# A change to a kernel

A Trainium2 kernel in raw Bass. Each change is traced through the code before it is run; then its result is given, and at the end why.

## The inputs

The reference program's inputs, by name, type and shape:

~~~text
x: float32 [50000, 128]
src: int32 [25000]
dst: int32 [25000]
edge_attr_128: float32 [25000, 128]
edge_type_1001: int32 [25000]
edge_weight: float32 [25000]
L0_gnn_W_self: float32 [2, 128, 128]
L0_gnn_b_self: float32 [2, 128]
L0_gnn_W_neigh: float32 [2, 128, 128]
L0_gnn_b_neigh: float32 [2, 128]
L0_gnn_layer_bias: float32 [2, 128]
L0_gnn_W_agg: float32 [128, 128]
L0_gnn_b_agg: float32 [128]
L1_gnn_W_lin: float32 [128, 128]
L1_gnn_b_lin: float32 [128]
L1_gnn_W_msg: float32 [128, 128]
L1_gnn_b_msg: float32 [128]
L1_gnn_W_upd: float32 [256, 128]
L1_gnn_b_upd: float32 [128]
L2_gnn_W1: float32 [256, 256]
L2_gnn_b1: float32 [256]
L2_gnn_ln_g: float32 [256]
L2_gnn_ln_b: float32 [256]
L2_gnn_W2: float32 [256, 128]
L2_gnn_b2: float32 [128]
L3_gnn_rel_emb: float32 [1001, 128]
L3_gnn_W1: float32 [128, 128]
L3_gnn_W2: float32 [128, 128]
L3_gnn_ln1_g: float32 [128]
L3_gnn_ln1_b: float32 [128]
L3_gnn_ln2_g: float32 [128]
L3_gnn_ln2_b: float32 [128]
~~~

## The kernel

This version passes the check below. Parts that the changes do not touch are left out, as marked.

~~~python
from contextlib import ExitStack
import concourse.bass as bass
from concourse import mybir
F32 = mybir.dt.float32
F16 = mybir.dt.float16
BF16 = mybir.dt.bfloat16
I32 = mybir.dt.int32
U16 = mybir.dt.uint16
ALU = mybir.AluOpType
ACT = mybir.ActivationFunctionType
AX_X = mybir.AxisListType.X
PE_ENGINE = mybir.EngineType.PE
# ... lines 13 to 19 left out
HID = 256
K = 4
ROWS = K * P
GROUPS = -(-N // ROWS)
LAST_NODES = (N - (GROUPS - 1) * ROWS) // K
XROWS = GROUPS * ROWS
# ... lines 26 to 48 left out
def pipeline(engine, n, unroll, stages, tail=1):
    ahead = min(item[1] for item in stages if item)
    stages = [item and (item[0], item[1] - ahead) for item in stages]
    lag_max = max(item[1] for item in stages if item)
    body = 2 * unroll
    first = -(-(lag_max + 4) // body) * body
    end = (n - tail) // body * body
    def step(j, u):
        for item in stages:
            if item is SETTLE:
                engine.drain()
                continue
            stage, lag = item
            slot = (u - lag) % unroll
            q = j + (u - lag - slot) // unroll
            i = q * unroll + slot
            if not isinstance(i, int) or 0 <= i < n:
                stage(i, q, slot)
    for t in range(first):
        step(t // unroll, t % unroll)
    with engine.Fori(first // body, end // body) as j:
        for u in range(body):
            step(2 * j + u // unroll, u % unroll)
    for t in range(end, n + lag_max):
        step(t // unroll, t % unroll)
def later(i, behind):
    return not isinstance(i, int) or i >= behind
def program(nc, t, out):
    ctx = ExitStack()
    with ctx:
# ... lines 79 to 84 left out
        x1_d, xa_d, xc_d, x5_d = (dram(f"nodes_{n}", (XROWS, D)) for n in ("l0", "a", "c", "l3"))
        sum_d = {n: dram(f"sums_{n}", (GROUPS * P, ROWS)) for n in ("l0a", "l0b", "l1", "l2", "l3a", "l3b")}
# ... lines 87 to 242 left out
        sums = node("sums", [P, 8, ROWS])
# ... lines 244 to 248 left out
        sums2 = node("sums2", [P, 4, ROWS])
        loaded_to = node.at
        xT = node("xT", [P, 4, ROWS])
        nT = node("nT", [P, 4, ROWS])
        res = node("res", [P, 4, K, D])
        xout = node("xout", [P, 4, K, D])
# ... lines 255 to 260 left out
        xb = node("xb", [P, 8, K, D])
        xbT = node("xbT", [P, 2, ROWS])
        res_b = node("res_b", [P, 4, K, D])
        hid = node("hid", [P, 4, K, HID])
# ... lines 265 to 318 left out
        WINDOWS = {"l0a": ("dst", SRC, t["x"], "weight"), "l0b": ("dst", SRC, x1_d, "weight"),
                   "l1": ("src", DST, xa_d, "plain"),
                   "l3a": ("dst", SRC, xc_d, "rel"), "l3b": ("dst", SRC, x5_d, "rel")}
# ... lines 322 to 334 left out
        PHASES = ("d0", "d1", "d2", "d3a", "d3b")
        def node_totals(phase):
            front, late_a, late_b = {"d0": (3, 0, 0), "d1": (3, 1, 0), "d2": (4, 1, 0),
                                     "d3a": (2, 1, 0), "d3b": (2, 1, 1)}[phase]
            used = {"d0": "tx xT add iv nT mm below act",
                    "d1": "root0 tx xT add iv nT mm act x2 y res var rstd norm",
                    "d2": "root0 tx xT nT mm res var rstd xb txb xbT hm hc hst root1 hrs hn th hT ob o res2 o2 root2 rstd2 norm",
                    "d3a": "root0 iv nT mm var rstd unit scaled norm act",
                    "d3b": "root0 root2 iv nT mm var rstd unit scaled shifted res2 o2 rstd2 norm"}[phase].split()
# ... lines 344 to 346 left out
            for slot in range(4):
                n = 16 * len(range(slot, GROUPS, 4))
                made[f"ra{slot}"] = late_a * n
# ... lines 350 to 371 left out
        FEEDS = {"d0": "l0a", "d1": "l0b", "d2": "l1", "d3a": "l3a", "d3b": "l3b"}
# ... lines 373 to 426 left out
        def _(sp):
# ... lines 428 to 476 left out
            def nodes(phase, front, front_free, late, ready, dest, lag):
                s = node_s[phase]
                sp.wait_ge(*edge_s[FEEDS[phase]]["step"](BUFFERS[FEEDS[phase]].free_below(loaded_to)))
                def fetch_rows(buf, table):
                    def fetch(i, slot, semaphore):
                        p = LAST_NODES if table.shape[0] == N and isinstance(i, int) and i == GROUPS - 1 else P
                        sp.dma_start(buf[0:p, slot, :, :], table[bass.ds(i * ROWS, p * K), :].rearrange("(p k) d -> p k d", k=K))\
                          .then_inc(semaphore, 16)
                    return fetch
                def fetch_block(buf, table, count):
                    def fetch(i, slot, semaphore):
                        sp.dma_start(buf[0:count, slot, :], table[bass.ds(i * count, count), :]).then_inc(semaphore, 16)
                    return fetch
                def fetch_row_to_all(buf, table):
                    def fetch(i, slot, semaphore):
                        sp.dma_start(buf[:, slot, :], table[bass.ds(i, 1), :].rearrange("a n -> (a n)").partition_broadcast(P))\
                          .then_inc(semaphore, 16)
                    return fetch
                KINDS = {"all": fetch_row_to_all, "rows": fetch_rows, "sums": lambda buf, table: fetch_block(buf, table, P),
                         "inv": lambda buf, table: fetch_block(buf, table, 3), "link": lambda buf, table: fetch_block(buf, table, 3 * K)}
                def load(i, q, slot):
                    if later(i, 8):
                        for f in front_free:
                            held(*s[f](i - 7))
                    if isinstance(i, int) and i < 8:
                        sums_stored(sp, phase, i)
                    elif isinstance(i, int) and i == 8:
                        sums_stored(sp, phase)
                    for kind, buf, table in front:
                        KINDS[kind](buf, table)(i, slot, s[f"in{slot}"].sem)
                def late_load(kind, buf, table, name, free):
                    def stage(i, q, slot):
                        if later(i, 4):
                            held(*s[free](i - 3))
                        KINDS[kind](buf, table)(i, slot % 4, s[f"{name}{slot % 4}"].sem)
                    return stage
                def store(i, q, slot):
                    held(*s[ready](i + 1))
                    p = LAST_NODES if dest is out and isinstance(i, int) and i == GROUPS - 1 else P
                    sp.dma_start(dest[bass.ds(i * ROWS, p * K), :].rearrange("(p k) d -> p k d", k=K),
                                 xout[0:p, slot % 4, :, :]).then_inc(s[f"st{slot % 4}"].sem, 16)
                pipeline(sp, GROUPS, 8, [(load, 0)] + [(late_load(*item[:-1]), item[-1]) for item in late] + [(store, lag)])
                stores_done(sp, phase)
                stage_end(sp)
            edges("l0a", 1)
            nodes("d0", [("rows", xin, t["x"]), ("sums", sums, sum_d["l0a"]), ("inv", inv3, inv_d["l0"])], ["tx", "nT"], [],
                  "act", x1_d, 9)
            edges("l0b", 2)
            nodes("d1", [("rows", xin, x1_d), ("sums", sums, sum_d["l0b"]), ("inv", inv3, inv_d["l0"])], ["tx", "nT"],
# ... lines 526 to 532 stand in the diff
            edges("l3b", 5)
            nodes("d3b", [("sums", sums, sum_d["l3b"]), ("inv", inv3, inv_d["l3"])], ["nT"],
                  [("rows", xin, x5_d, "ra", "mm", 1), ("rows", xres, xc_d, "rb", "shifted", 5)], "norm", out, 13)
        @block.gpsimd
        def _(pool):
            def held(semaphore, value):
                pool.wait_ge(semaphore, value)
                pool.sem_inc(pool_step, 1)
            pool.memset(ident[:, :], 0.0)
            pool.memset(neg_half[:, :], -0.5)
            pool.memset(pos_half[:, :], 0.5)
            pool.memset(below_p[:, :], 0.0)
            pool.memset(upto_p[:, :], 0.0)
            pool.drain().then_inc(s_const, 1)
            pool.wait_ge(s_const, 1)
            pool.affine_select(out=ident[:, :], in_=ident[:, :], compare_op=ALU.not_equal, fill=1.0, base=0,
                               pattern=[[-1, P]], channel_multiplier=1)
            pool.affine_select(out=below_p[:, :], in_=below_p[:, :], compare_op=ALU.is_ge, fill=1.0, base=0,
                               pattern=[[-1, P]], channel_multiplier=1)
            pool.affine_select(out=upto_p[:, :], in_=upto_p[:, :], compare_op=ALU.is_gt, fill=1.0, base=0,
                               pattern=[[-1, P]], channel_multiplier=1)
            pool.iota(node_of[:, :], pattern=[[1, K], [K, P]], base=0, channel_multiplier=0, allow_small_or_imprecise_dtypes=True)
            pool.iota(iota_t[:, :], pattern=[[1, STEPS + 3]], base=0, channel_multiplier=0, allow_small_or_imprecise_dtypes=True)
            pool.iota(iota_p[:, :], pattern=[[P, 2]], base=0, channel_multiplier=1, allow_small_or_imprecise_dtypes=True)
            pool.iota(iota_e[:, :], pattern=[[1, TILES]], base=0, channel_multiplier=TILES, allow_small_or_imprecise_dtypes=True)
            pool.drain().then_inc(s_const, 1)
            def scatter(name, rows):
                n = SORTS.index(name)
                for b in range(BATCHES):
                    if b >= 4:
                        held(s_scat[b % 4], base_of(n, b % 4) + 64 * (b // 4))
                    of = rows(b)
                    for k in range(b * K, b * K + K):
                        pool.indirect_dma_start(out=rec_d[name], out_offset=bass.IndirectOffsetOnAxis(ap=place[name][:, k:k + 1], axis=0),
                                                in_=of(k), in_offset=None)\
                            .then_inc(s_scat[b % 4], 16)
                for b in range(4):
                    held(s_scat[b], base_of(n + 1, b))
                pool.sem_inc(s_scattered, 1)
            def as_placed(b):
                if b % 7 == 0:
                    held(s_place, b // 7 + 1)
                if b % 4 == 3:
# ... lines 576 to 609 left out
                            .then_inc(s[f"got{b % 4}"].sem, 16)
            def add_x(i, q, slot):
                s = node_s["d1"]
                held(*s["xT"](i + 1))
                held(*s[f"in{slot}"](48 * (q + 1)))
                pool.tensor_tensor(sums[:, slot, :], sums[:, slot, :], xT[:, slot % 4, :], ALU.add).then_inc(s["add"].sem, 1)
            def join(i, q, slot):
                s = node_s["d1"]
                held(*s["act"](i + 1))
                if later(i, 2):
                    held(*s["y"](i - 1))
                pool.tensor_tensor(x2T[:, slot % 2, :], above[:, slot % 2, :], below[:, slot % 2, :], ALU.subtract)\
                    .then_inc(s["x2"].sem, 1)
            def scale(phase, layer):
                s = node_s[phase]
                def stage(i, q, slot):
                    held(*s["unit"](i + 1))
                    pool.tensor_tensor(aff[:, slot, :, :], aff[:, slot, :, :],
                                       g3[:, layer:layer + 1, :].to_broadcast([P, K, D]), ALU.mult).then_inc(s["scaled"].sem, 1)
                return stage
            def power(phase, n, ready, done):
                s = node_s[phase]
                def stage(i, q, slot):
                    held(*s[ready](i + 1))
                    at = slot % 4
                    pool.tensor_tensor(rstd[:, n, at, :], vare[:, n, at, :], neg_half[:, :], ALU.pow)\
                        .then_inc(s[f"root{n}"].sem, 1)
                    held(*s[f"root{n}"](i + 1))
                    pool.tensor_tensor(shift[:, n, at, :], negmean[:, n, at, :], rstd[:, n, at, :], ALU.mult)\
                        .then_inc(s[done].sem, 1)
                return stage
            def rel_rows(half):
                b = half // 2
                if half % 2 == 0 and b >= 4:
                    held(rel_put[b % 4], 16 * (b // 4))
                for k in range(2 * (half % 2), 2 * (half % 2) + 2):
                    pool.indirect_dma_start(out=rel_get[:, b % 4, k, :], out_offset=None, in_=rel_d,
                                            in_offset=bass.IndirectOffsetOnAxis(ap=sorted_by["dst"][:, b * K + k, TYPE:TYPE + 1], axis=0))\
                        .then_inc(rel_got[b % 4], 16)
            def rel_store(b):
                held(rel_got[b % 4], 64 * (b // 4 + 1))
                pool.dma_start(rel_edge_d[:, b * K:(b + 1) * K, :], rel_get[:, b % 4, :, :]).then_inc(rel_put[b % 4], 16)
            def d2():
# ... lines 653 to 662 stand in the diff
                    if i % 2 and 4 <= i < GROUPS + 4:
                        rel_store(i // 2 - 2)
                for b in range(4):
                    held(rel_put[b], 16 * len(range(b, BATCHES, 4)))
            def beside(phase, last, work):
                work()
                for name in last:
                    held(*node_s[phase][name](GROUPS))
                pool.sem_inc(s_stage, 1)
            edges("l0a", 1)
            beside("d0", (), lambda: scatter("src", as_turned))
            edges("l0b", 2)
            beside("d1", ("add", "x2", "rstd"), lambda: pipeline(pool, GROUPS, 8, [(add_x, 4), (join, 8), (power("d1", 0, "var", "rstd"), 12)]))
            edges("l1", 3)
            beside("d2", ("hrs", "rstd", "rstd2"), d2)
            edges("l3a", 4)
            beside("d3a", ("scaled", "rstd"), lambda: pipeline(pool, GROUPS, 8, [(scale("d3a", 0), 8), (power("d3a", 0, "var", "rstd"), 6)]))
            edges("l3b", 5)
            beside("d3b", ("scaled", "rstd", "rstd2"), lambda: pipeline(pool, GROUPS, 8, [(scale("d3b", 1), 8), (power("d3b", 0, "var", "rstd"), 6),
                                                      (power("d3b", 2, "o2", "rstd2"), 10)]))
        @block.vector
        def _(dve):
            dve.memset(dst_i[:, :], int(NO_NODE))
            dve.memset(src_i[:, :], int(NO_NODE))
            dve.memset(type_i[:, :], 0)
            dve.memset(weight[:, :], 0.0)
            dve.drain().then_inc(s_cdve, 1)
            dve.memset(bias3[:, :], 0.0)
            dve.memset(bmsg_k[:, :], 0.0)
            dve.memset(brow[:, :, :], 0.0)
            dve.drain().then_inc(s_cdve, 1)
            dve.memset(ones[:, :], 1.0)
            dve.memset(link3[:, :, :], 1.0)
            dve.memset(ahead[:, 0, :], 0.0)
            dve.wait_ge(s_const, 2)
            dve.tensor_copy(ident_bf[:, :], ident[:, :])
            dve.tensor_scalar(pad[:, :], iota_e[:, :], float(E), None, ALU.is_ge)
            dve.drain().then_inc(s_cdve, 1)
            def members(name, nodes):
                dve.tensor_scalar(part_i[:, :], nodes[:, :], 9, None, ALU.arith_shift_right)
                dve.tensor_scalar(key_i[:, :], nodes[:, :], ROWS - 1, None, ALU.bitwise_and)
                dve.drain()
# ... lines 705 to 766 left out
            def lows(name):
                n = SORTS.index(name)
                def some(i):
                    for j in range(28):
                        if not isinstance(i, int) or j >= 4:
# ... lines 772 to 952 left out
            def row_stats(*items, behind=1):
                def rows(n, buf, given):
                    def stage(i, q, slot):
                        for there in given:
                            dve.wait_ge(*there(i + 1))
                        for k in range(K):
                            dve.bn_stats(stat[:, n, k, :], buf[:, slot % buf.shape[1], k, :])
                    return stage
                def halves(n):
                    def stage(i, q, slot):
                        for k in range(K):
                            dve.bn_aggr(mv[:, n, slot % 4, k, :], stat[:, n, k, :])
                    return stage
                def moments(n, done):
                    def stage(i, q, slot):
                        at = slot % 4
                        dve.tensor_scalar(negmean[:, n, at, :], mv[:, n, at, :, 0:1].rearrange("p k a -> p (k a)"), -1.0, None, ALU.mult)
                        dve.tensor_scalar(vare[:, n, at, :], mv[:, n, at, :, 1:2].rearrange("p k a -> p (k a)"), EPS, None, ALU.add)\
                           .then_inc(done.sem, 1)
                    return stage
                return ([SETTLE] + [(rows(n, buf, given), lag) for lag, n, buf, done, *given in items] +
                        [(moments(n, done), lag + 1) for lag, n, buf, done, *given in items if behind] +
                        [SETTLE] + [(halves(n), lag) for lag, n, buf, done, *given in items] +
                        ([] if behind else [SETTLE] + [(moments(n, done), lag) for lag, n, buf, done, *given in items]))
            def loaded(s, q, slot, count):
                dve.wait_ge(*s[f"in{slot}"](16 * count * (q + 1)))
            def loaded_late(s, q, slot):
                dve.wait_ge(*s[f"ra{slot % 4}"](16 * (2 * q + slot // 4 + 1)))
            def rows_of(bank):
                return ps[:, bank, :].rearrange("p (k d) -> p k d", k=K)
            def average(s, bank, ready=None, front=None, banks=2):
                def stage(i, q, slot):
# ... lines 985 to 989 left out
                    if later(i, 4):
                        dve.wait_ge(*s["mm"](i - 3))
                    dve.tensor_tensor(nT[:, slot % 4, :], sums[:, slot, :], ps[:, bank + slot % banks, :], ALU.mult).then_inc(s["nT"].sem, 1)
                return stage
            def d0():
                s = node_s["d0"]
                def add_x(i, q, slot):
                    loaded(s, q, slot, 3)
                    dve.wait_ge(*s["xT"](i + 1))
                    dve.tensor_tensor(sums[:, slot, :], sums[:, slot, :], xT[:, slot % 4, :], ALU.add).then_inc(s["add"].sem, 1)
                def leaky(i, q, slot):
                    dve.wait_ge(*s["below"](i + 1))
                    if later(i, 4):
                        dve.wait_ge(*s[f"st{slot % 4}"](16 * (2 * q + slot // 4)))
                    dve.scalar_tensor_tensor(out=xout[:, slot % 4, :, :].rearrange("p k d -> p (k d)"), in0=ps[:, 4 + slot % 4, :],
                                             scalar=0.0, in1=below[:, slot % 2, :], op0=ALU.max, op1=ALU.subtract).then_inc(s["act"].sem, 1)
                pipeline(dve, GROUPS, 8, [SETTLE, (average(s, 0, "add"), 5), (add_x, 4), (leaky, 8)])
            def d1():
                s = node_s["d1"]
                def residual(i, q, slot):
                    dve.wait_ge(*s["y"](i + 1))
                    loaded_late(s, q, slot)
                    if later(i, 4):
                        dve.wait_ge(*s["norm"](i - 3))
                    dve.tensor_tensor(res[:, slot % 4, :, :], rows_of(6 + slot % 2), xres[:, slot % 4, :, :], ALU.add).then_inc(s["res"].sem, 1)
                pipeline(dve, GROUPS, 8, [(average(s, 0, "add"), 5), (residual, 10)] + row_stats((10, 0, res, s["var"])))
                nodes_of_steps("src")
            def d2():
                s = node_s["d2"]
                def residual(i, q, slot):
                    dve.wait_ge(*s["mm"](i + 1))
                    if later(i, 4):
                        dve.wait_ge(*s["xb"](i - 3))
                    dve.scalar_tensor_tensor(out=res[:, slot % 4, :, :], in0=rows_of(0), scalar=0.0,
                                             in1=xin[:, slot, :, :], op0=ALU.max, op1=ALU.add).then_inc(s["res"].sem, 1)
                def mean(i, q, slot):
                    loaded(s, q, slot, 4)
                    if later(i, 4):
                        dve.wait_ge(*s["mm"](i - 3))
                    dve.tensor_tensor(nT[:, slot % 4, :], sums[:, slot, :], inv_all[:, slot, :], ALU.mult).then_inc(s["nT"].sem, 1)
                def hidden(i, q, slot):
                    if isinstance(i, int) and i == 0:
                        sums_stored(dve, "d2")
                    dve.wait_ge(*s["hm"](i + 1))
                    if later(i, 4):
                        dve.wait_ge(*s["th"](i - 3))
                    dve.tensor_tensor(hid[:, slot % 4, :, :], ps[:, 4:6, :].rearrange("p b (j d) -> p (b j) d", j=2),
                                      b_hid[:, :].rearrange("p (a d) -> p a d", a=1).to_broadcast([P, K, HID]), ALU.add)\
                       .then_inc(s["hc"].sem, 1)
                def hidden_norm(i, q, slot):
                    dve.wait_ge(*s["hrs"](i + 1))
                    at = slot % 4
                    for k in range(K):
                        last = dve.tensor_scalar(hid[:, at, k, :], hid[:, at, k, :], mv[:, 1, at, k, 0:1],
                                          rstd[:, 1, at, k:k + 1], ALU.subtract, ALU.mult)
                    last.then_inc(s["hn"].sem, 1)
                def last_residual(i, q, slot):
                    dve.wait_ge(*s["o"](i + 1))
                    if later(i, 4):
# ... lines 1049 to 1056 stand in the diff
                    dve.wait_ge(*s["scaled"](i + 1))
                    a = aff[:, slot, :, :]
                    if not layer:
                        dve.tensor_tensor(a, a, b3[:, layer:layer + 1, :].to_broadcast([P, K, D]), ALU.add).then_inc(s["norm"].sem, 1)
                        return
                    dve.wait_ge(*s["shifted"](i + 1))
                    dve.tensor_tensor(a, a, rows_of(6 + slot % 2), ALU.add).then_inc(s["res2"].sem, 1)
                pipeline(dve, GROUPS, 8, [(average(s, 4, None, 2), 3), (add_beta, 9)] +
                         row_stats((5, 0, products_d3, s["var"], s["mm"]), *([(9, 2, aff, s["o2"])] if layer else []), behind=0))
            def nodes(phase):
                phase()
                stage_end(dve)
            edges("l0a", 1)
            nodes(d0)
            edges("l0b", 2)
            nodes(d1)
            edges("l1", 3)
            nodes(d2)
            edges("l3a", 4)
            nodes(lambda: d3("d3a", 0))
            edges("l3b", 5)
            nodes(lambda: d3("d3b", 1))
        @block.scalar
        def _(act):
            act.wait_ge(s_cdve, 1)
            for name, tile in (("src", src_i), ("edge_type_1001", type_i), ("edge_weight", weight)):
                for part, ap in edge_parts(name, tile):
                    act.dma_start(part, ap).then_inc(s_eload, 16)
            act.dma_start(rel_in[:, :, :], t["L3_gnn_rel_emb"].rearrange("(p r) d -> p r d", r=11)).then_inc(s_rel_in, 16)
            for b in range(BATCHES):
                if b >= ROW_RING:
                    act.wait_ge(s_scat[b % 4], 64 * (b // 4 - 1))
                if b == 0:
                    act.wait_ge(s_record, 1)
                for part, ap in attr_parts(b):
                    act.dma_start(part, ap).then_inc(s_row[b % ROW_RING], 16)
                act.dma_start(row[:, b % ROW_RING, :, 0:FIELDS], record[:, b * K:b * K + K, :]).then_inc(s_row[b % ROW_RING], 16)
            act.wait_ge(s_cdve, 3)
            reload(act, "dst")
            act.wait_ge(s_sorted, 16)
            stage_end(act)
            def edges(name, n):
# ... lines 1099 to 1102 left out
                halves = ((0, sum_d[name]), (1, sum_d["l2"]))[0:1 + w.pair]
# ... lines 1104 to 1125 left out
            def norm(phase, dest, done, free, rows=None, n=0, ready="rstd"):
                rows = res if rows is None else rows
                s = node_s[phase]
                ring = dest.shape[1]
                def stage(i, q, slot):
                    at = slot % 4
                    act.wait_ge(*s[ready](i + 1))
                    if later(i, ring):
                        if free:
                            act.wait_ge(*s[free](i - ring + 1))
                        else:
                            act.wait_ge(*s[f"st{at}"](16 * (2 * q + slot // 4)))
                    for k in range(K):
                        last = act.activation(dest[:, slot % ring, k, :], rows[:, slot % rows.shape[1], k, :], ACT.Identity,
                                              bias=shift[:, n, at, k:k + 1], scale=rstd[:, n, at, k:k + 1])
                    last.then_inc(s[done].sem, 1)
                return stage
            def copy_xT(s, bank=2, banks=2):
                def stage(i, q, slot):
                    act.wait_ge(*s["tx"](i + 1))
                    if later(i, 4):
                        act.wait_ge(*s["mm"](i - 3))
                    act.activation(xT[:, slot % 4, :], ps[:, bank + slot % banks, :], ACT.Copy).then_inc(s["xT"].sem, 1)
                return stage
            def d0():
                s = node_s["d0"]
                def negative(i, q, slot):
                    act.wait_ge(*s["mm"](i + 1))
                    if later(i, 2):
                        act.wait_ge(*s["act"](i - 1))
                    act.activation(below[:, slot % 2, :], ps[:, 4 + slot % 4, :], ACT.Relu, scale=-SLOPE).then_inc(s["below"].sem, 1)
                pipeline(act, GROUPS, 8, [(negative, 7), (copy_xT(s), 3)])
            def d1():
                s = node_s["d1"]
                def leaky(i, q, slot):
                    act.wait_ge(*s["mm"](i + 1))
                    if later(i, 2):
                        act.wait_ge(*s["x2"](i - 1))
                    act.activation(above[:, slot % 2, :], ps[:, 4 + slot % 2, :], ACT.Relu, bias=b_l0b[:, :])
                    act.activation(below[:, slot % 2, :], ps[:, 4 + slot % 2, :], ACT.Relu, bias=b_below[:, :], scale=-SLOPE)\
                       .then_inc(s["act"].sem, 1)
                pipeline(act, GROUPS, 8, [(leaky, 7), (copy_xT(s), 3), (norm("d1", xout, "norm", None), 13)])
            def d2():
                s = node_s["d2"]
                def copy_xbT(i, q, slot):
                    act.wait_ge(*s["txb"](i + 1))
                    if later(i, 2):
                        act.wait_ge(*s["hm"](i - 1))
                    act.activation(xbT[:, slot % 2, :], ps[:, 2, :], ACT.Copy).then_inc(s["xbT"].sem, 1)
                def silu(i, q, slot):
                    act.wait_ge(*s["th"](i + 1))
                    if later(i, 2):
                        act.wait_ge(*s["o"](i - 1))
                    for h in range(2):
                        last = act.activation(hidT[:, slot % 2, h, :], ps[:, 6 + h, :], ACT.Silu, bias=ln_b[:, h:h + 1], scale=ln_g[:, h:h + 1])
                    last.then_inc(s["hT"].sem, 1)
                def last_bias(i, q, slot):
                    if later(i, 1):
# ... lines 1184 to 1191 stand in the diff
                    act.wait_ge(*s["norm"](i + 1))
                    if later(i, 4):
                        act.wait_ge(*s[f"st{slot % 4}"](16 * (2 * q + slot // 4)))
                    act.activation(xout[:, slot % 4, :, :], aff[:, slot, :, :], ACT.Relu).then_inc(s["act"].sem, 1)
                pipeline(act, GROUPS, 8, [(norm("d3b", xout, "norm", None, aff, 2, "rstd2"), 11) if layer else (relu, 10),
                                          (norm(phase, aff, "unit", "norm" if layer else "act", products_d3), 7)])
            def nodes(phase):
                phase()
                stage_end(act)
            edges("l0a", 1)
            nodes(d0)
            edges("l0b", 2)
            nodes(d1)
            edges("l1", 3)
            nodes(d2)
            edges("l3a", 4)
            nodes(lambda: d3("d3a", 0))
            edges("l3b", 5)
            nodes(lambda: d3("d3b", 1))
        @block.tensor
        def _(pe):
            def four_members(name, chunk):
                return member[:, bass.ds(chunk * K, K), :].rearrange("p k b -> p (k b)")
            def over_four(ap):
                return ap.rearrange("p (a b) -> p a b", a=1).to_broadcast([ap.shape[0], K, GROUPS])
            def moved(name):
                n = SORTS.index(name)
                for i in range(BATCHES):
                    pe.wait_ge(s_member, 4 * n + K * i // BATCHES + 1)
                    if (K * i + K - 1) // BATCHES > K * i // BATCHES:
                        pe.wait_ge(s_member, 4 * n + (K * i + K - 1) // BATCHES + 1)
                    h = i % CHUNKS % 2
                    last = pe.matmul(ps[:, 2 + h, 0:K * GROUPS], ident_bf[:, :], four_members(name, i), start=(i < 2),
                                     stop=(i >= BATCHES - 2), skip_group_check=True)
                last.then_inc(s_hist, 1)
                pe.wait_ge(s_summed, n + 1)
                pe.matmul(ps[0:GROUPS, 6, 0:P], in_all[:, :], ones[:, :], start=True, stop=True, skip_group_check=True).then_inc(s_total, 1)
                for h in range(2):
                    x = ps[:, 4 + h, 0:K * GROUPS]
                    pe.matmul(x, below_p[:, :], over_four(in_all[:, :]), start=True, stop=False, skip_group_check=True)
                    pe.matmul(x, ident[:, :], ahead[:, K * h:K * h + K, :].rearrange("p q b -> p (q b)"), start=False, stop=False,
                              skip_group_check=True)
# ... lines 1234 to 1251 left out
            def counted(name):
# ... lines 1253 to 1255 left out
                def some(i):
                    for j in range(28):
                        pe.wait_ge(s_low, TILES * n + i * 28 + j + 1)
                        pe.matmul(ps[0:GROUPS, 1, :], member[:, bass.ds(i * 28 + j, 1), :].rearrange("p a b -> p (a b)"),
                                  low_hit[:, j % 4, :], start=(isinstance(i, int) and j == 0), stop=False, skip_group_check=True)\
# ... lines 1261 to 1292 left out
            def edges(name, n):
# ... lines 1294 to 1305 left out
                def products(i, slot, bank):
# ... lines 1307 to 1317 left out
                for q in range(FOURS):
# ... lines 1319 to 1322 left out
                    for j in range(min(K, STEPS - K * q)):
                        products(K * q + j, of[j], of[K + j])
# ... lines 1325 to 1330 left out
            def first(i):
                return isinstance(i, int) and i == 0
            def transposes(s, phase, front):
                def stage(i, q, slot):
# ... lines 1335 to 1337 left out
                    if later(i, 2):
                        pe.wait_ge(*s["xT"](i - 1))
# ... lines 1340 to 1343 left out
            def spread(s, bank, front, phase=None):
                def stage(i, q, slot):
# ... lines 1346 to 1348 left out
                    if later(i, 2):
                        pe.wait_ge(*s["nT"](i - 1))
# ... lines 1351 to 1356 left out
            def d0():
                s = node_s["d0"]
                def products(i, q, slot):
                    pe.wait_ge(*s["xT"](i + 1))
                    pe.wait_ge(*s["nT"](i + 1))
                    if later(i, 4):
                        pe.wait_ge(*s["act"](i - 3))
                    b = 4 + slot % 4
                    bias(b, BL0, K, D)
                    for k in range(K):
                        c = slice(k * P, (k + 1) * P)
                        pe.matmul(ps[:, b, c], xT[:, slot % 4, c], w_self[:, 0, :], start=False, stop=False, skip_group_check=True)
                        last = pe.matmul(ps[:, b, c], nT[:, slot % 4, c], w_neigh[:, 0, :], start=False, stop=(k == K - 1),
                                         skip_group_check=True)
                    last.then_inc(s["mm"].sem, 1)
                pipeline(pe, GROUPS, 8, [(products, 6), (transposes(s, "d0", 3), 2), (spread(s, 0, 3, "d0"), 4)])
            def d1():
                s = node_s["d1"]
                def products(i, q, slot):
                    pe.wait_ge(*s["xT"](i + 1))
                    pe.wait_ge(*s["nT"](i + 1))
                    if later(i, 2):
                        pe.wait_ge(*s["act"](i - 1))
                    b = 4 + slot % 2
                    pe.matmul(ps[:, b, :], w_self[:, 1, :], xT[:, slot % 4, :], start=True, stop=False)
                    pe.matmul(ps[:, b, :], w_neigh[:, 1, :], nT[:, slot % 4, :], start=False, stop=True).then_inc(s["mm"].sem, 1)
                def final(i, q, slot):
                    pe.wait_ge(*s["x2"](i + 1))
                    if later(i, 2):
                        pe.wait_ge(*s["res"](i - 1))
                    b = 6 + slot % 2
                    bias(b, BAGG, K, D)
                    for k in range(K):
                        c = slice(k * P, (k + 1) * P)
                        last = pe.matmul(ps[:, b, c], x2T[:, slot % 2, c], w_agg[:, :], start=False, stop=(k == K - 1), skip_group_check=True)
                    last.then_inc(s["y"].sem, 1)
                pipeline(pe, GROUPS, 8, [(final, 9), (products, 6), (transposes(s, "d1", 3), 2), (spread(s, 0, 3, "d1"), 4)])
                pe.wait_ge(*s["res"](GROUPS))
                nodes_of_steps("src")
            def d2():
                s = node_s["d2"]
                def turn(i, q, slot):
                    if first(i):
                        groups_out(pe, "d2", GROUPS - 2)
# ... lines 1401 to 1408 stand in the diff
                def products(i, q, slot):
                    if first(i):
                        groups_out(pe, "d2", GROUPS)
                    pe.wait_ge(*s["xT"](i + 1))
                    pe.wait_ge(*s["nT"](i + 1))
                    if later(i, 1):
                        pe.wait_ge(*s["res"](i))
                    pe.matmul(ps[:, 0, :], link3[:, slot, :], bmsg_k[:, :], start=True, stop=False, skip_group_check=True)
                    for k in range(K):
                        c = slice(k * P, (k + 1) * P)
                        pe.matmul(ps[:, 0, c], xT[:, slot % 4, c], w_c1[:, :], start=False, stop=False, skip_group_check=True)
                        last = pe.matmul(ps[:, 0, c], nT[:, slot % 4, c], w_c2[:, :], start=False, stop=(k == K - 1), skip_group_check=True)
# ... lines 1421 to 1427 stand in the diff
                def hidden(i, q, slot):
                    pe.wait_ge(*s["xbT"](i + 1))
                    pe.wait_ge(*s[f"ra{slot % 4}"](16 * (2 * q + slot // 4 + 1)))
                    if later(i, 1):
                        pe.wait_ge(*s["hc"](i))
                    for b in range(2):
                        for j in range(2):
                            k = 2 * b + j
                            c = slice(k * P, (k + 1) * P)
                            o = ps[:, 4 + b, j * HID:(j + 1) * HID]
                            pe.matmul(o, xbT[:, slot % 2, c], w_h[:, 0, :], start=(j == 0), stop=False, skip_group_check=True)
                            last = pe.matmul(o, sums2[:, slot % 4, c], w_h[:, 1, :], start=False, stop=(j == 1), skip_group_check=True)
                    last.then_inc(s["hm"].sem, 1)
                def turn_hidden(i, q, slot):
                    pe.wait_ge(*s["hn"](i + 1))
                    if later(i, 1):
                        pe.wait_ge(*s["hT"](i))
                    for h in range(2):
                        for k in range(K):
                            last = pe.transpose(ps[:, 6 + h, k * P:(k + 1) * P], hid[:, slot % 4, k, h * P:(h + 1) * P], ident[:, :])
                    last.then_inc(s["th"].sem, 1)
                def last_products(i, q, slot):
                    pe.wait_ge(*s["hT"](i + 1))
                    pe.wait_ge(*s["ob"](i + 1))
                    for k in range(K):
                        c = slice(k * P, (k + 1) * P)
                        for h in range(2):
# ... lines 1455 to 1461 stand in the diff
                    if first(i):
                        groups_out(pe, phase, GROUPS)
                    pe.wait_ge(*s[f"ra{slot % 4}"](16 * (2 * q + slot // 4 + 1)))
                    pe.wait_ge(*s["nT"](i + 1))
                    if later(i, 4):
                        pe.wait_ge(*s["unit"](i - 3))
                    pe.matmul(ps[:, slot % 4, :], ident[:, :], xin[:, slot % 4, :, :].rearrange("p k d -> p (k d)"), start=True, stop=False,
                              skip_group_check=True)
                    for k in range(K):
                        c = slice(k * P, (k + 1) * P)
                        last = pe.matmul(ps[:, slot % 4, c], nT[:, slot % 4, c], w_r[:, layer, :], start=False, stop=(k == K - 1),
                                         skip_group_check=True)
                    last.then_inc(s["mm"].sem, 1)
                def shifted(i, q, slot):
                    pe.wait_ge(*s[f"rb{slot % 4}"](16 * (2 * q + slot // 4 + 1)))
                    if later(i, 2):
                        pe.wait_ge(*s["res2"](i - 1))
                    b = 6 + slot % 2
                    bias(b, BLN, K, D)
                    pe.matmul(ps[:, b, :], ident[:, :], xres[:, slot % 4, :, :].rearrange("p k d -> p (k d)"), start=False, stop=True,
                              skip_group_check=True).then_inc(s["shifted"].sem, 1)
                pipeline(pe, GROUPS, 8, ([(shifted, 8)] if layer else []) + [(products, 4), (spread(s, 4, 2), 2)])
            def nodes(phase):
                phase()
                stage_end(pe)
            edges("l0a", 1)
            nodes(d0)
            edges("l0b", 2)
            nodes(d1)
            edges("l1", 3)
            nodes(d2)
            edges("l3a", 4)
            nodes(lambda: d3("d3a", 0))
            edges("l3b", 5)
            nodes(lambda: d3("d3b", 1))
_TURNED = ("L0_gnn_W_self", "L0_gnn_W_neigh", "L0_gnn_W_agg", "L1_gnn_W_lin", "L1_gnn_W_msg", "L3_gnn_W1", "L3_gnn_W2")
def kernel(**inputs):
    import numpy as _np
    import concourse.bacc as _bacc
    from concourse import mybir as _mybir
    from concourse.bass_utils import run_bass_kernel_spmd as _run
    nc = _bacc.Bacc("TRN2", target_bir_lowering=False, num_devices=1)
# ... lines 1504 to 1515 left out
~~~

## The check

Each version is built for the chip and then run in the instruction-level simulator with its race detector on. The run must end, and the outputs must be finite and agree with the reference within bounds. A version can fail by a data race, a semaphore race, a deadlock, NaN or inf, wrong values, a read of memory that it has not written, or a refusal by the build. The simulator fills memory that was never written with NaN and refuses most reads of bytes that still belong to an earlier tile. The race detector takes semaphore waits and drains, with what follows from them, as order. Queue order serves between TensorE's matmuls and transposes, except in the row-tile case below; on another engine it does not order a compute instruction's write after an earlier compute instruction's read, whatever the distance. It also counts as data races, when nothing orders them, two engines on one PSUM bank and 32-partition quadrant, reads included; two matmuls from different row tiles of one tiling mode into one bank and quadrant; and two Pool instructions in which different Q7 cores both read or both write the same 16 partitions, the cores being counted from each operand's start partition. A wait on an engine's compute instruction covers its earlier compute instructions. Most reads of SBUF or PSUM bytes last written under another tensor's name are refused, padding included.

## Change 1, to the kernel above

~~~diff
--- before.py
+++ after.py
@@ -526,7 +526,7 @@
                   [("rows", xres, t["x"], "ra", "res", 7)], "norm", xa_d, 14)
             edges("l1", 3)
             nodes("d2", [("rows", xin, xa_d), ("sums", sums, sum_d["l1"]), ("all", inv_all, inv_d["l1"]), ("link", link3, linked_d)],
-                  ["res", "nT", "mm"], [("sums", sums2, sum_d["l2"], "ra", "hm", 2)], "norm", xc_d, 13)
+                  ["res", "nT", "mm"], [("sums", sums2, sum_d["l2"], "ra", "hm", 2)], "norm", xc_d, 10)
             edges("l3a", 4)
             nodes("d3a", [("sums", sums, sum_d["l3a"]), ("inv", inv3, inv_d["l3"])], ["nT"], [("rows", xin, xc_d, "ra", "mm", 1)],
                   "act", x5_d, 12)
@@ -653,10 +653,10 @@
                 hidden_root = power("d2", 1, "hst", "hrs")
                 first_root = power("d2", 0, "var", "rstd")
                 last_root = power("d2", 2, "o2", "rstd2")
-                for i in range(GROUPS + 11):
+                for i in range(GROUPS + 8):
                     if i < GROUPS:
                         rel_rows(i)
-                    for root, behind in ((hidden_root, 7), (first_root, 3), (last_root, 11)):
+                    for root, behind in ((hidden_root, 5), (first_root, 2), (last_root, 8)):
                         g = i - behind
                         if 0 <= g < GROUPS:
                             root(g, g // 8, g % 8)
@@ -1049,8 +1049,8 @@
                         dve.wait_ge(*s["norm"](i - 3))
                     dve.scalar_tensor_tensor(out=res_b[:, slot % 4, :, :], in0=xb[:, slot, :, :], scalar=2.0,
                                              in1=rows_of(1), op0=ALU.mult, op1=ALU.add).then_inc(s["res2"].sem, 1)
-                pipeline(dve, GROUPS, 8, [(last_residual, 10), (hidden, 6), (hidden_norm, 8), (residual, 2), (mean, 1)] +
-                         row_stats((7, 1, hid, s["hst"]), (3, 0, res, s["var"]), (11, 2, res_b, s["o2"]), behind=0))
+                pipeline(dve, GROUPS, 8, [(last_residual, 8), (hidden, 5), (hidden_norm, 6), (residual, 2), (mean, 1)] +
+                         row_stats((5, 1, hid, s["hst"]), (2, 0, res, s["var"]), (8, 2, res_b, s["o2"]), behind=0))
             def d3(phase, layer):
                 s = node_s[phase]
                 def add_beta(i, q, slot):
@@ -1184,8 +1184,8 @@
                         act.wait_ge(*s["res2"](i))
                     act.activation(ps[:, 1, :].rearrange("p (k d) -> p k d", k=K),
                                    b_out[:, :].rearrange("p (a d) -> p a d", a=1).to_broadcast([P, K, D]), ACT.Copy).then_inc(s["ob"].sem, 1)
-                pipeline(act, GROUPS, 8, [(silu, 9), (copy_xbT, 5), (last_bias, 9), (copy_xT(s, 2, 1), 1), (norm("d2", xb, "xb", "res2"), 4),
-                                          (norm("d2", xout, "norm", None, res_b, 2, "rstd2"), 12)])
+                pipeline(act, GROUPS, 8, [(silu, 7), (copy_xbT, 4), (last_bias, 7), (copy_xT(s, 2, 1), 1), (norm("d2", xb, "xb", "res2"), 3),
+                                          (norm("d2", xout, "norm", None, res_b, 2, "rstd2"), 9)])
             def d3(phase, layer):
                 s = node_s[phase]
                 def relu(i, q, slot):
@@ -1401,8 +1401,8 @@
                     pe.wait_ge(*s[f"in{slot}"](16 * 4 * (q + 1)))
                     if later(i, 1):
                         pe.wait_ge(*s["xT"](i))
-                    if later(i, 4):
-                        pe.wait_ge(*s["xbT"](i - 3))
+                    if later(i, 3):
+                        pe.wait_ge(*s["xbT"](i - 2))
                     for k in range(K):
                         last = pe.transpose(ps[:, 2, k * P:(k + 1) * P], xin[:, slot, k, :], ident[:, :])
                     last.then_inc(s["tx"].sem, 1)
@@ -1421,7 +1421,7 @@
                     last.then_inc(s["mm"].sem, 1)
                 def turn_again(i, q, slot):
                     pe.wait_ge(*s["xb"](i + 1))
-                    pe.wait_ge(*s["xT"](min(i + 4, GROUPS) if isinstance(i, int) else i + 4))
+                    pe.wait_ge(*s["xT"](min(i + 3, GROUPS) if isinstance(i, int) else i + 3))
                     for k in range(K):
                         last = pe.transpose(ps[:, 2, k * P:(k + 1) * P], xb[:, slot, k, :], ident[:, :])
                     last.then_inc(s["txb"].sem, 1)
@@ -1455,7 +1455,7 @@
                             last = pe.matmul(ps[:, 1, c], hidT[:, slot % 2, h, c], w_o[:, h, :], start=False,
                                              stop=(k == K - 1 and h == 1), skip_group_check=True)
                     last.then_inc(s["o"].sem, 1)
-                pipeline(pe, GROUPS, 8, [(last_products, 10), (turn_hidden, 9), (hidden, 6), (turn_again, 5), (products, 2), (turn, 1)])
+                pipeline(pe, GROUPS, 8, [(last_products, 8), (turn_hidden, 7), (hidden, 5), (turn_again, 4), (products, 2), (turn, 1)])
             def d3(phase, layer):
                 s = node_s[phase]
                 def products(i, q, slot):
~~~

### Trace

1. Hunks in order.
- SP `nodes("d2", ...)`: store lag 13 to 10 (`xout`, `st0..3`, `norm`).
- Pool loop: `GROUPS + 11` to `GROUPS + 8`; roots (7, 3, 11) to (5, 2, 8) (`rstd`, `shift`, `negmean`, `vare`).
- DVE: last_residual 10 to 8, hidden 6 to 5, hidden_norm 8 to 6; statistics (7, 3, 11) to (5, 2, 8).
- ACT: silu 9 to 7, copy_xbT 5 to 4, last_bias 9 to 7, norm into `xb` 4 to 3, norm into `xout` 12 to 9.
- PE `turn`: wait `xbT(i - 3)` from 4 becomes `xbT(i - 2)` from 3, bank 2.
- PE `turn_again`: wait `xT(i+4)` becomes `xT(i+3)`, bank 2.
- PE lags: last_products 8, turn_hidden 7, hidden 5, turn_again 4; products 2 and turn 1 stay.

2. Do loop bounds still suit symbolic trips? `ahead` is 1 on DVE, ACT and PE, giving lag_max 7, 8, 7 and `first` = 16. On SP `ahead` is 0 and lag_max 10, so `first` = ceil(14/16)*16 = 16, where it was 32 for 13. `later` returns True for symbolic i. The smallest symbolic i is 9 on DVE, 8 on ACT (xout norm, ring 4), 14 for the xb norm (ring 8), 9 on PE, and 16 for SP `load`, which needs 8. SP late loads begin at 14, needing 4. The integer cases `i < 8` and `i == 8` of `load` lie within the sixteen unrolled steps. Tails run to `n + lag_max`, so every item is visited once. Pool's last root needs i = GROUPS - 1 + 8 = GROUPS + 7, exactly the last trip. `rel_store` needs i up to GROUPS + 3 and keeps it. Counts in `node_totals` therefore stay.

3. Bank 2, the place where waits changed. In step T, PE runs turn_again(T-4), then products(T-2), then turn(T-1). First trips: turn(0) step 1, turn(1) step 2 after `xT(1)`, turn(2) step 3 after `xT(2)`. Step 4: turn_again(0) waits `xT(3)`, so the copy of turn(2) is finished. Then turn(3) has `later(3, 3)` and waits `xbT(1)`, so copy_xbT(0) is finished. Is i=2 unguarded? Step 3 would have turn_again(-1), which does not exist.

4. Middle trip, T = 40: turn_again(36) waits `xT(39)`, group 38, the last one turned in step 39. turn(39) waits `xT(39)` and `xbT(37)`, group 36, the one just turned again. Both readers of bank 2 are closed before each write.

5. Tail of bank 2. Step G+1: turn_again(G-3) waits `xT(min(G, GROUPS))`, the copy of group G-1. Step G+2: turn_again(G-2) has no turn before it that waited for copy_xbT(G-3). Is that write open? In that step `hidden` for T-5 = G-3 precedes it and waits `xbT(i + 1)`, which includes G-3. The same wait covers the last one, G-1 against G-2. Closed there.

6. Deadlock within PE step T. last_products(T-8) needs silu and last_bias of T-8, ACT step T-1. turn_hidden(T-7) needs hidden_norm(T-7), DVE step T-1, and silu(T-8). hidden(T-5) needs copy_xbT(T-5), ACT T-1, and `hc(i)`, group T-6, DVE T-1. turn_again(T-4) needs the xb norm of T-4, ACT T-1. products(T-2) needs copy_xT(T-2), mean(T-2) and residual(T-3), all step T-1. Only turn(T-1) needs a same-step event, copy_xbT(T-4).

7. ACT step T: silu(T-7) needs turn_hidden of PE step T; copy_xbT(T-4) needs turn_again of step T, earlier than turn. last_bias(T-7) needs `res2(i)`, group T-8, the first stage of DVE step T, which needs last_products(T-8), PE's first stage. copy_xT(T-1) follows turn(T-1); turn needed copy_xbT, which stands before it on ACT. The xb norm of T-3 needs Pool's first_root(T-3), Pool trip T-1. The xout norm of T-9 needs last_root(T-9), Pool T-1. No cycle.

8. DVE and Pool. DVE hidden(T-5) needs PE hidden in step T. hidden_norm(T-6) needs hidden_root(T-6), Pool T-1, fed by `hst(T-6)`, end of DVE T-1. residual(T-2) needs products of PE T, before turn. Pool trip T has hidden_root(T-5), first_root(T-2), last_root(T-8), each fed by moments at the end of DVE step T. Nothing in DVE step T asks for Pool trip T. The relation is acyclic.

9. Statistics now sit in the step of their writer: `hidden` 5 with rows 5, `residual` 2 with rows 2, last_residual 8 with rows 8. Are the reads of `hid`, `res`, `res_b` after completed writes? row_stats starts with `SETTLE`, an `engine.drain()`. A drain also parts `rows` from `halves`, and with `behind=0` one more parts `halves` from `moments`. The Trainium skill's page on VectorE warns that same-engine read after write is unsafe without a wait; the drains stand in that place.

10. hidden_norm(T-6) rewrites `hid` in place and reads `mv[:, 1, at]`. Both were used by DVE in step T-1: bn_stats reads before two further drains, bn_aggr writes before the last drain. Only `moments` follows that last drain, and it reads `mv` and writes `negmean` and `vare`, not `mv` or `hid`. The neighbour hidden(T-5) writes another slot of four.

11. Four-deep rings. Group i+4's residual waits `xb(i+1)`, so ACT's norm of i and thus Pool's power of i are finished before `res`, `negmean`, `vare`, `rstd` of n=0 are reused. For n=1, hidden(i+4) waits `th(i+1)`, after `hn` and `hrs`. For n=2 last_residual(i+4) waits `norm(i+1)`. Pool's own rewrites of `rstd` and `shift` follow `var`, `hst` or `o2` of i+4, hence the same chains.

12. Other rings. `xb` has 8 slots; the norm for i waits `res2(i-7)`, group i-8, whose residual came after PE's turn_again. `xbT` waits `hm(i-1)`, `hidT` waits `o(i-1)`. Banks 4-5 wait `hc(i)`, 6-7 wait `hT(i)`, bank 1 waits `res2(i)`, bank 0 waits `res(i)`. None of these depends on a lag.

13. SP step T: load(T) needs `res`, `nT`, `mm` of T-8; late_load(T-2) needs `hm` of T-6, PE step T-1, which needs loads only to T-2; store(T-10) needs the xout norm, ACT step T-1. The norm of i waits the store of i-4, SP step i+6, while ACT is in i+9; that store waits only norm(i-4). Each `st`, `ra` and `in` semaphore still has its earlier value waited before the next increment.

14. Start of the phase: `sums_stored(dve, "d2")` at hidden(0) now falls in DVE step 5. Its body is left out; hidden(0) remains the first write of `hid`. Every later `res_b` write still follows it. PE keeps `groups_out(..., GROUPS)` at products(0), step 2, before bank 4 is written at step 5. ACT's first write of bank 1 still follows silu(0), hence that PE chain.

15. Weighing: no fault found. The riskiest access is turn's write of bank 2 after copy_xbT has read it, closed by `pe.wait_ge(*s["xbT"](i - 2))`; the matching turn_again write is closed by the `xT` wait with `min(i + 3, GROUPS)`. What remains is risk in left-out helpers. The forecast is a pass.

Verdict before the run: it passes the check (chance of passing: 91 in 100).

### Result

The version passed the check. It also gave the right result on a Trainium2 chip.

## Why change 1 passed

A near version deadlocked:

~~~text
DeadlockException: Deadlock detected!
simulate(): machine quiescent with 22 timeline(s) still parked — deadlock:
  core 0 I-10503: parked on SemWait { wait: SyncWait { sync_type: semaphore, id: 228, ant_name: Some("n_var"), wait_mode: sem_ge_imm, wait_value: Some(101), wait_reg: None }, receive_overhead_ns: 8 }
  core 0 I-21035: parked on SemWait { wait: SyncWait { sync_type: semaphore, id: 201, ant_name: Some("n_mm"), wait_mode: sem_ge_imm, wait_value: Some(199), wait_reg: None }, receive_overhead_ns: 7 }
[cut]
~~~

From that version to this one:

~~~diff
--- before.py
+++ after.py
@@ -1402,6 +1402,6 @@
                     if later(i, 1):
                         pe.wait_ge(*s["xT"](i))
-                    if later(i, 4):
-                        pe.wait_ge(*s["xbT"](i - 3))
+                    if later(i, 3):
+                        pe.wait_ge(*s["xbT"](i - 2))
                     for k in range(K):
                         last = pe.transpose(ps[:, 2, k * P:(k + 1) * P], xin[:, slot, k, :], ident[:, :])
@@ -1422,5 +1422,5 @@
                 def turn_again(i, q, slot):
                     pe.wait_ge(*s["xb"](i + 1))
-                    pe.wait_ge(*s["xT"](min(i + 4, GROUPS) if isinstance(i, int) else i + 4))
+                    pe.wait_ge(*s["xT"](min(i + 3, GROUPS) if isinstance(i, int) else i + 3))
                     for k in range(K):
                         last = pe.transpose(ps[:, 2, k * P:(k + 1) * P], xb[:, slot, k, :], ident[:, :])
~~~

In `d2`, bank 2 receives both `turn` and `turn_again`. On PE, step T issues `turn_again` of group T-4 before `turn` of group T-1. The easiest break is the count that `turn_again` waits for.

This version waits `xT(i + 3)`, that is `xT(T-1)`. It means the copy of group T-2, whose `turn` stood in step T-1. The converse write is held by `pe.wait_ge(*s["xbT"](i - 2))`. For i = T-1 it covers group T-4, which was turned again just before.

The near version kept `i + 4`. In step 4, `turn_again(0)` then needs `xT(4)`, the copy of group 3, but `turn(3)` stands later in that same PE step. PE can never reach it. `products(2)` is also behind the stuck wait, so mm and var of group 2 never come.

The message shows waits for `n_mm` at 199 and `n_var` at 101. With an unprinted GROUPS of 98 these would be 2·98+3 and 98+3, exactly group 2, so the link is likely; the PE instruction itself is not named in the uncut lines.

With lag 5 in the kernel before the change, `xT(i + 4)` again meant `xT(T-1)`, already issued. The rule is from the code: an in-order queue must not wait for a result of its own later instruction.

The trace in hindsight. The forecast was right. Steps 3 and 4 decided it: they recount `xT(3)` at step 4 and `xT(39)` at step 40 as copies of groups turned one step earlier. Step 5 closes the tail through the wait in `hidden`. Step 6 leaves the `xT` wait of `turn_again` out of its list, but step 4 had covered it. Step 14 rests on the left-out bodies of `sums_stored` and `groups_out`; the result settles that doubt for the simulator, and the chip run gave the right result too.

To carry over. When pipeline lags shrink on a queue where two stages share a PSUM bank, recompute each wait offset between them as a group and step number, and check that the awaited group's producer was issued before the wait and that the reader of the previous content is covered.
